# A change to a kernel

A Trainium2 kernel in Tile for eight cores. Each change is traced through the code before it is run; then its result is given, and at the end why.

## The reference

~~~python
import numpy as np
import jax
import jax.numpy as jnp
def _softmax(x, axis=-1):
    return jax.nn.softmax(x, axis=axis)
def _gelu(x):
    return jax.nn.gelu(x, approximate=True)
def _silu(x):
    return jax.nn.silu(x)
def _sigmoid(x):
    return jax.nn.sigmoid(x)
def _layernorm(x, axis=-1, eps=1e-05):
    m = jnp.mean(x, axis=axis, keepdims=True)
    v = jnp.var(x, axis=axis, keepdims=True)
    return (x - m) / jnp.sqrt(v + eps)
def _scatter_add(tgt, idx, src, axis=0):
    return tgt.at[idx].add(src)
def _segment_sum(src, seg, n):
    return jax.ops.segment_sum(src, seg, n)
kernel_name = 'mk_xattn_ffn_d1_seqx_r2_4e8f8d'
def setup_float32(seed: int=0):
    np.random.seed(seed)
    _w = jnp.asarray
    def _rec_inputs():
        import jax
        import jax.numpy as jnp
        _rk = jax.random.key(0)
        x = -0.0002928 + 1 * jax.random.normal(jax.random.fold_in(_rk, 1), (2, 2048, 512), jnp.float32)
        _lenS = 2048 - jax.random.randint(jax.random.fold_in(_rk, 7), (2,), 0, max(1, 2048 // 4) + 1, jnp.int32)
        _lenS2 = 77 - jax.random.randint(jax.random.fold_in(_rk, 8), (2,), 0, max(1, 77 // 4) + 1, jnp.int32)
        _ctx_1024P = jax.random.normal(jax.random.fold_in(_rk, 11), (2, 16, 512), jnp.float32)
        _ctx_1024c = jax.random.dirichlet(jax.random.fold_in(_rk, 511), 0.3 * jnp.ones((16,), jnp.float32), (2, 77))
        _ctx_1024t = jnp.einsum('bsk,bkd->bsd', _ctx_1024c, _ctx_1024P)
        _ctx_1024t = _ctx_1024t * jax.lax.rsqrt(jnp.mean(jnp.square(_ctx_1024t)) + 1e-12) * 0.953939
        ctx_1024 = -1.39393e-06 + 0.999914 * (_ctx_1024t + 0.3 * jax.random.normal(jax.random.fold_in(_rk, 611), (2, 77, 512), jnp.float32))
        return (x, ctx_1024)
    x, ctx_1024 = _rec_inputs()
    def _L0_xattn_setup():
        import jax, jax.numpy as jnp
        import numpy as np
        DIM = 512
        NUM_HEADS = 16
        HEAD_DIM = DIM // NUM_HEADS
        key = jax.random.key(0)
        ks = jax.random.split(key, 11)
        B, N, C = (2, 1024, DIM)
        s = 1.0 / np.sqrt(C)
        inp = {'q': jax.random.normal(ks[0], (B, N, C), jnp.float32), 'k': jax.random.normal(ks[1], (B, N, C), jnp.float32), 'v': jax.random.normal(ks[2], (B, N, C), jnp.float32), 'Wq': jax.random.normal(ks[3], (C, C), jnp.float32) * s, 'bq': jnp.zeros((C,), jnp.float32), 'Wk': jax.random.normal(ks[4], (C, C), jnp.float32) * s, 'bk': jnp.zeros((C,), jnp.float32), 'Wv': jax.random.normal(ks[5], (C, C), jnp.float32) * s, 'bv': jnp.zeros((C,), jnp.float32), 'Wo': jax.random.normal(ks[6], (C, C), jnp.float32) * s, 'bo': jnp.zeros((C,), jnp.float32)}
        return inp
    _L0_xattn_all = _L0_xattn_setup()
    _L0_xattn_in = {k: v for k, v in _L0_xattn_all.items() if k in ('Wq', 'bq', 'Wk', 'bk', 'Wv', 'bv', 'Wo', 'bo')}
    del _L0_xattn_all
    def _L0_ffn_setup():
        import jax, jax.numpy as jnp
        import numpy as np
        QMAX = 127.0
        def _ste_round(v):
            return v + jax.lax.stop_gradient(jnp.round(v) - v)
        def _act_fake_quant(x, clip_factor):
            scale = jax.nn.sigmoid(clip_factor) * jnp.max(jnp.abs(x)) / QMAX
            return jnp.clip(_ste_round(x / scale), -QMAX - 1.0, QMAX) * scale
        def _weight_fake_quant(w):
            scale = jnp.max(jnp.abs(w), axis=1, keepdims=True) / QMAX
            return jnp.clip(_ste_round(w / scale), -QMAX - 1.0, QMAX) * scale
        key = jax.random.key(0)
        k1, k2, k3, k4 = jax.random.split(key, 4)
        B, S, H, I = (8, 4096, 512, 1408)
        return {'x': jax.random.normal(k1, (B, S, H), dtype=jnp.float32), 'clip_x': jnp.full((1,), 4.0, dtype=jnp.float32), 'clip_down': jnp.full((1,), 4.0, dtype=jnp.float32), 'w_gate': jax.random.normal(k2, (I, H), dtype=jnp.float32) * 0.02, 'w_up': jax.random.normal(k3, (I, H), dtype=jnp.float32) * 0.02, 'w_down': jax.random.normal(k4, (H, I), dtype=jnp.float32) * 0.02}
    _L0_ffn_all = _L0_ffn_setup()
    _L0_ffn_in = {k: v for k, v in _L0_ffn_all.items() if k in ('clip_x', 'clip_down', 'w_gate', 'w_up', 'w_down')}
    del _L0_ffn_all
    return {'x': x, 'ctx_1024': ctx_1024, 'L0_xattn_Wq': _L0_xattn_in['Wq'], 'L0_xattn_bq': _L0_xattn_in['bq'], 'L0_xattn_Wk': _L0_xattn_in['Wk'], 'L0_xattn_bk': _L0_xattn_in['bk'], 'L0_xattn_Wv': _L0_xattn_in['Wv'], 'L0_xattn_bv': _L0_xattn_in['bv'], 'L0_xattn_Wo': _L0_xattn_in['Wo'], 'L0_xattn_bo': _L0_xattn_in['bo'], 'L0_ffn_clip_x': _L0_ffn_in['clip_x'], 'L0_ffn_clip_down': _L0_ffn_in['clip_down'], 'L0_ffn_w_gate': _L0_ffn_in['w_gate'], 'L0_ffn_w_up': _L0_ffn_in['w_up'], 'L0_ffn_w_down': _L0_ffn_in['w_down']}
def reference_float32(x, ctx_1024, L0_xattn_Wq, L0_xattn_bq, L0_xattn_Wk, L0_xattn_bk, L0_xattn_Wv, L0_xattn_bv, L0_xattn_Wo, L0_xattn_bo, L0_ffn_clip_x, L0_ffn_clip_down, L0_ffn_w_gate, L0_ffn_w_up, L0_ffn_w_down):
    import jax
    import jax.numpy as jnp
    def _L0_xattn_ref(q, k, v, Wq, bq, Wk, bk, Wv, bv, Wo, bo):
        import jax, jax.numpy as jnp
        import numpy as np
        DIM = 512
        NUM_HEADS = 16
        HEAD_DIM = DIM // NUM_HEADS
        B, Nq, C = q.shape
        Nkv = k.shape[1]
        H, D = (NUM_HEADS, HEAD_DIM)
        qh = (q @ Wq.T + bq).reshape(B, Nq, H, D).transpose(0, 2, 1, 3)
        kh = (k @ Wk.T + bk).reshape(B, Nkv, H, D).transpose(0, 2, 1, 3)
        vh = (v @ Wv.T + bv).reshape(B, Nkv, H, D).transpose(0, 2, 1, 3)
        scale = D ** (-0.5)
        attn = jax.nn.softmax(jnp.einsum('bhqd,bhkd->bhqk', qh, kh) * scale, axis=-1)
        out = jnp.einsum('bhqk,bhkd->bhqd', attn, vh)
        out = out.transpose(0, 2, 1, 3).reshape(B, Nq, C)
        return out @ Wo.T + bo
    def _L0_ffn_ref(x, clip_x, clip_down, w_gate, w_up, w_down):
        import jax, jax.numpy as jnp
        import numpy as np
        QMAX = 127.0
        def _ste_round(v):
            return v + jax.lax.stop_gradient(jnp.round(v) - v)
        def _act_fake_quant(x, clip_factor):
            scale = jax.nn.sigmoid(clip_factor) * jnp.max(jnp.abs(x)) / QMAX
            return jnp.clip(_ste_round(x / scale), -QMAX - 1.0, QMAX) * scale
        def _weight_fake_quant(w):
            scale = jnp.max(jnp.abs(w), axis=1, keepdims=True) / QMAX
            return jnp.clip(_ste_round(w / scale), -QMAX - 1.0, QMAX) * scale
        xq = _act_fake_quant(x, clip_x[0])
        gate = jnp.einsum('bsh,ih->bsi', xq, _weight_fake_quant(w_gate))
        up = jnp.einsum('bsh,ih->bsi', xq, _weight_fake_quant(w_up))
        h = _act_fake_quant(jax.nn.silu(gate) * up, clip_down[0])
        return jnp.einsum('bsi,hi->bsh', h, _weight_fake_quant(w_down))
    x = x + _L0_xattn_ref(_layernorm(x, axis=-1), ctx_1024, ctx_1024, L0_xattn_Wq, L0_xattn_bq, L0_xattn_Wk, L0_xattn_bk, L0_xattn_Wv, L0_xattn_bv, L0_xattn_Wo, L0_xattn_bo)
    x = x + _L0_ffn_ref(_layernorm(x, axis=-1), L0_ffn_clip_x, L0_ffn_clip_down, L0_ffn_w_gate, L0_ffn_w_up, L0_ffn_w_down)
    return x
_drawn_inputs = setup_float32
def setup_float32(seed=0):
    import zlib
    import numpy as np
    out = dict(_drawn_inputs(seed))
    spreads = {'L0_xattn_bq': (0.0, 0.32),
     'L0_xattn_bk': (0.0, 0.8),
     'L0_xattn_bv': (0.0, 0.1),
     'L0_xattn_bo': (0.0, 0.1)}
    factors = {}
    for name, (base, spread) in spreads.items():
        noise = np.random.default_rng([zlib.crc32(name.encode()), seed]).standard_normal(out[name].shape)
        drawn = base * np.exp(spread * noise) if base else spread * noise
        out[name] = jnp.asarray(drawn.astype(out[name].dtype))
    for name, factor in factors.items():
        out[name] = (out[name] * factor).astype(out[name].dtype)
    return out
def setup_inputs():
    return {k: jnp.asarray(v).astype(jnp.bfloat16) for k, v in setup_float32(0).items()}
def reference(**inputs):
    out = reference_float32(**{k: v.astype(jnp.float32) for k, v in inputs.items()})
    return jax.tree.map(lambda v: v.astype(jnp.bfloat16), out)
~~~

## The kernel

This version passes the check below. Lines that stand in the diff are not repeated here, as marked.

~~~python
from contextlib import ExitStack
import concourse.bass as bass
from concourse import mybir
from concourse.libnrt import PhysicalAddress, get_dma_mask_from_physical, logical_to_physical_core_id
from concourse.masks import make_identity
F32 = mybir.dt.float32
BF = mybir.dt.bfloat16
I8 = mybir.dt.int8
ALU = mybir.AluOpType
AF = mybir.ActivationFunctionType
X = mybir.AxisListType.X
ALL = ("core_a", "core_b", "hbm")
G8 = [list(range(8))]
NT = 11
NK = 77
def input_shard_spec():
    s = {"x": ("core_a", ("core_b", "hbm"), None), "ctx_1024": ("core_a", None, None)}
    for n in ("L0_xattn_Wq", "L0_xattn_Wk", "L0_xattn_Wv", "L0_xattn_Wo",
              "L0_ffn_w_gate", "L0_ffn_w_up", "L0_ffn_w_down"):
        s[n] = (ALL, None)
    return s
def kernel(tc, ins, outs):
    nc = tc.nc
    out = outs[0]
    with ExitStack() as es:
        sb = es.enter_context(tc.sbuf_pool(name="sb", bufs=1))
        wk = es.enter_context(tc.sbuf_pool(name="wk", bufs=2))
        es.enter_context(tc.manual_schedule(engines={mybir.EngineType.PE, mybir.EngineType.Activation,
                                                     mybir.EngineType.DVE, mybir.EngineType.Pool}))
# ... lines 30 to 36 stand in the diff
        def PA(shape, dt=F32):
            return ps.tile(shape, dt, name="pa", tag="a", bufs=4)
        def PS2(shape, dt=F32):
            return ps.tile(shape, dt, name="pb", tag="s", bufs=2)
        wA = S("wA", [128, 2, 512], BF)
        xt = S("xt", [128, 4, 512], BF)
        ctx = S("ctx", [NK, 512], BF)
        bqk = S("bqk", [8, 128], BF)
        bvb = S("bvb", [NK, 512], BF)
        bob = S("bob", [128, 512], BF)
        clip = S("clip", [128, 2], BF)
        wgu = S("wgu", [96, 4, 512], BF)
        wdn = S("wdn", [64, 1408], BF)
        xin = ins["x"].rearrange("b (t p) c -> p (b t) c", p=128)
        wg, wu = ins["L0_ffn_w_gate"], ins["L0_ffn_w_up"]
        nc.sync.dma_start(out=wA[0:64, 0], in_=ins["L0_xattn_Wk"][:, :])
# ... lines 53 to 73 stand in the diff
        make_identity(nc, idf[:])
        mh = S("mh", [128, 1])
# ... lines 76 to 87 stand in the diff
        WT = S("WT", [128, 2, 8, 512], BF)
        WKQ = WT[:, 0].rearrange("p r (j c k) -> p k c (r j)", c=4, k=2)
        WVO = WT[:, 1].rearrange("p r (c k j) -> p k c r j", c=4, k=2)
        payG = S("payG", [128, 16, 4, 2, NT], BF)
        payD = S("payD", [128, NT, 64], BF)
        wallG = S("wallG", [128, 8, 1408], BF)
        wallD = S("wallD", [128, 8, NT * 64], BF)
        WGU = wallG[:].rearrange("p r (q c k t) -> p k c t (r q)", q=16, c=4, k=2)
# ... lines 96 to 112 stand in the diff
            mv[t] = sb.tile([128, 3], F32, name=f"mv{dd}{t}")
            rs[t] = sb.tile([128, 2], F32, name=f"rs{dd}{t}")
            nc.vector.bn_stats(out=st[:], in_=src)
            nc.vector.bn_aggr(out=mv[t][:, 0:2], in_=st[:])
            nc.vector.tensor_scalar(out=mv[t][:, 2:3], in0=mv[t][:, 1:2], scalar1=1e-5, scalar2=None, op0=ALU.add)
        def ln_pow(t):
            nc.gpsimd.tensor_tensor(out=rs[t][:, 0:1], in0=mv[t][:, 2:3], in1=mh[:], op=ALU.pow)
        def ln1_norm(t):
            xn[t] = wk.tile([128, 512], BF, name="xn", bufs=4)
            nc.vector.tensor_scalar(out=xn[t][:], in0=xt[:, t], scalar1=mv[t][:, 0:1], scalar2=rs[t][:, 0:1],
                                    op0=ALU.subtract, op1=ALU.mult)
        def ln1_tr(t):
            p = PA([128, 4, 128], BF)
            for c in range(4):
                nc.tensor.transpose(p[:, c], xn[t][:, c * 128:(c + 1) * 128], idb[:])
            nc.scalar.copy(out=xnT[:, :, t * 128:(t + 1) * 128], in_=p[:])
        def watt(s):
            p = PA([128, 4, 128], BF)
            for c in range(4):
                nc.tensor.transpose(p[:, c], wA[:, s, c * 128:(c + 1) * 128], idb[:])
            if s == 0:
                nc.scalar.copy(out=payA[:, 0].rearrange("p (j c k) -> p c k j", c=4, k=2),
                               in_=p[:].rearrange("p c (k j) -> p c k j", k=2))
            else:
                nc.scalar.copy(out=payA[:, 1], in_=p[:].rearrange("p c f -> p (c f)"))
        def amax_w(s):
            n = 96 if s % 2 == 0 else 80
            nc.vector.tensor_reduce(out=amx[0:n, s:s + 1], in_=wgu[0:n, s], axis=X, op=ALU.max,
                                    apply_absolute_value=True)
        def inv_w(a, b):
            nc.vector.tensor_scalar(out=scl[:, a:b], in0=amx[:, a:b], scalar1=1.0 / 127.0, scalar2=None, op0=ALU.mult)
            nc.vector.reciprocal(out=winv[:, a:b], in_=scl[:, a:b])
        w8, wq = {}, {}
        def quant_w(s):
            n = 96 if s % 2 == 0 else 80
            w8[s] = wk.tile([96, 512], I8, name="w8")
            wq[s] = wk.tile([96, 512], BF, name="wq")
            nc.scalar.activation(out=w8[s][0:n], in_=wgu[0:n, s], func=AF.Copy, scale=winv[0:n, s:s + 1])
            nc.gpsimd.tensor_copy(out=wq[s][0:n], in_=w8[s][0:n])
        def tr_w(s):
            n = 96 if s % 2 == 0 else 80
            T0, nT = (0, 6) if s % 2 == 0 else (6, 5)
# ... lines 155 to 244 stand in the diff
            nc.vector.tensor_copy(out=nmaxT[:, t * 128:(t + 1) * 128], in_=p[:])
        eT = {}
        def scores(hf, dp):
# ... lines 248 to 373 stand in the diff
            m = S(name + "m", [128, 1])
            nc.vector.reduce_max(out=m[:], in_=col, axis=X)
            p = PA([128, 128])
            nc.tensor.matmul(p[:], lhsT=m[:].to_broadcast([128, 128]), rhs=idf[:], start=True, stop=True)
            m2 = S(name + "m2", [128, 1])
            nc.vector.reduce_max(out=m2[:], in_=p[:], axis=X)
            inc = cc.remote_dma_broadcast_einops(al[:], m2[:], remote_sem=cc.sems[5 + which],
                                                 repeat="R p f -> S p (R f)")
            cc.wait_inc(cc.sems[5 + which], inc, acquire=[al[:]])
            sc = S(name + "sc", [128, 1])
            iv = S(name + "iv", [128, 1])
            nc.vector.reduce_max(out=sc[:], in_=al[:], axis=X)
            nc.vector.tensor_scalar(out=sc[:], in0=sc[:], scalar1=kc[:, which:which + 1], scalar2=None, op0=ALU.mult)
            nc.vector.reciprocal(out=iv[:], in_=sc[:])
            return sc, iv
        sx, ix = global_scale(am2[:], 0, xal, "gx")
        xq = S("xq", [128, 4, 512], BF)
        x8 = [wk.tile([128, 512], I8, name="x8", bufs=4) for c in range(4)]
        for c in (1, 3):
            nc.scalar.activation(out=x8[c][:], in_=xT[c // 2][:, c % 2], func=AF.Copy, scale=ix[:])
        nc.vector.tensor_scalar(out=x8[0][:], in0=xT[0][:, 0], scalar1=ix[:], scalar2=None, op0=ALU.mult)
        nc.vector.tensor_copy(out=xq[:, 0], in_=x8[0][:])
        nc.vector.tensor_copy(out=xq[:, 1], in_=x8[1][:])
# ... lines 397 to 410 stand in the diff
            for k, pp in ((0, pg), (1, pu)):
                for c in range(4):
                    nc.tensor.matmul(pp[:], lhsT=WGU[:, k, c, T], rhs=xq[:, c], start=(c == 0), stop=(c == 3))
            sg = wk.tile([128, 512], F32, name="sg")
            nc.scalar.activation(out=sg[:], in_=pg[:], func=AF.Silu, scale=gsc[:, T, 0:1])
            nc.vector.scalar_tensor_tensor(out=hT[:, :, T], in0=pu[:].rearrange("p (t r) -> p t r", t=4),
                                           scalar=gsc[:, T, 1:2], in1=sg[:].rearrange("p (t r) -> p t r", t=4),
# ... lines 418 to 430 stand in the diff
        big = lt.tile([128, 8, 4, 512], BF, name="big")
        hq, h8 = {}, {}
        def quant_h(t):
            h8[t] = wk.tile([128, NT, 128], I8, name="h8")
            hq[t] = wk.tile([128, NT, 128], BF, name="hq")
            nc.vector.tensor_scalar(out=h8[t][:, 0:4], in0=hT[:, t, 0:4], scalar1=ih[:], scalar2=None, op0=ALU.mult)
            for a, b in ((4, 8), (8, 11)):
                nc.scalar.activation(out=h8[t][:, a:b], in_=hT[:, t, a:b], func=AF.Copy, scale=ih[:])
            for a, b in ((0, 4), (4, 8), (8, 11)):
                nc.vector.tensor_copy(out=hq[t][:, a:b], in_=h8[t][:, a:b])
        def down(t):
            for hf in range(2):
                cols = slice(hf * 256, hf * 256 + 256)
                p = PA([128, 256])
                for T in range(NT):
                    nc.tensor.matmul(p[:], lhsT=hq[t][:, T], rhs=WDN[:, T, 4 * hf:4 * hf + 4],
                                     start=(T == 0), stop=(T == NT - 1))
                yt = wk.tile([128, 256], F32, name="yt")
                nc.vector.tensor_tensor(out=yt[:], in0=p[:], in1=swh[:, cols], op=ALU.mult)
                nc.vector.tensor_tensor(out=y[:, t, cols], in0=yt[:], in1=x1[:, t, cols], op=ALU.add)
        quant_h(0)
        nc.vector.tensor_scalar(out=swh[:], in0=swd[:], scalar1=sh[:], scalar2=None, op0=ALU.mult)
        quant_h(1)
        down(0)
        quant_h(2)
        down(1)
        quant_h(3)
        down(2)
        down(3)
        ov = out.rearrange("b (r t p) (h c) -> t h p (b r) c", t=4, p=128, h=2)
        bv = big[:].rearrange("p r t (h c) -> p r t h c", h=2)
        yv = y[:].rearrange("p t (h c) -> p t h c", h=2)
        with tc.collective(replica_groups=G8, shared_outs=[big[:]], sems=8) as c2:
            for arm in tc.SwitchCoreId([mybir.EngineType.Pool, mybir.EngineType.SP], n=256):
                base = arm.logical - arm.logical % 8
                rank = arm.logical % 8
                def phys(r):
                    return PhysicalAddress.from_phys(
                        logical_to_physical_core_id((base % 128) + r, (arm.logical // 128) % 4, trn_type="TRN2"))
                tgt = phys(0)
                mask = get_dma_mask_from_physical(arm.pa.phys, tgt.phys)
                for i in range(8):
                    c2.remote_dma(bv[:, rank, i // 2, i % 2], yv[:, i // 2, i % 2], remote_sem=c2.sems[i],
                                  pid=tgt.pnc, routing_id=tgt.rid, dma_engine_mask=mask)
                if rank == 0:
                    tot = sum(bin(get_dma_mask_from_physical(phys(r).phys, tgt.phys)).count("1") for r in range(8))
                    for i in range(8):
                        c2.wait_inc(c2.sems[i], tot, acquire=[bv[:, :, i // 2, i % 2]])
                    for i in range(8):
                        nc.sync.dma_start(out=ov[i // 2, i % 2], in_=bv[:, :, i // 2, i % 2])
~~~

## The check

Each version is built for the chip and then run in the instruction-level simulator with its race detector on. The run must end, and the outputs must be finite and agree with the reference within bounds. A version can fail by a data race, a semaphore race, a deadlock, NaN or inf, wrong values, a read of memory that it has not written, or a refusal by the build. The simulator fills memory that was never written with NaN and refuses most reads of bytes that still belong to an earlier tile. Tile gives a tile its slot at its first write; tiles of one tag take their slots in the order in which the code first writes them, while other ready work may be reordered; a deadlock over slots is found when the kernel is built.

## Change 1, to the kernel above

~~~diff
--- before.py
+++ after.py
@@ -30,7 +30,7 @@
         ps = es.enter_context(tc.psum_pool(name="ps", bufs=4))
         ea = ExitStack()
         at = ea.enter_context(tc.sbuf_pool(name="at", bufs=1))
-        attn = {"wA", "ctx", "payA", "WT", "xnT", "QT", "kbd", "V", "nmax", "nmaxT", "oT", "ctxT", "bvb", "bob", "xt",
+        attn = {"wA", "ctx", "payA", "WT", "xnT", "QT", "kT", "Vx", "nmax", "nmaxT", "ctxT", "bvb", "bob", "xt",
                 "sel"}
         def S(name, shape, dt=F32):
             return (at if name in attn else sb).tile(shape, dt, name=name)
@@ -53,21 +53,22 @@
         nc.scalar.dma_start(out=wA[64:128, 0], in_=ins["L0_xattn_Wq"][:, :])
         nc.sync.dma_start(out=xt[:, 0], in_=xin[:, 0])
         nc.scalar.dma_start(out=xt[:, 1], in_=xin[:, 1])
+        nc.scalar.preload_act_table(AF.Exp)
         nc.sync.dma_start(out=wA[0:64, 1], in_=ins["L0_xattn_Wv"][:, :])
-        nc.scalar.dma_start(out=wA[64:128, 1], in_=ins["L0_xattn_Wo"][:, :])
+        nc.sync.dma_start(out=wA[64:128, 1], in_=ins["L0_xattn_Wo"][:, :])
         nc.sync.dma_start(out=xt[:, 2:4], in_=xin[:, 2:4])
+        nc.sync.dma_start(out=ctx[:], in_=ins["ctx_1024"][0, :, :])
+        nc.sync.dma_start(out=bqk[0:4], in_=ins["L0_xattn_bq"].rearrange("(t p) -> t p", p=128))
+        nc.sync.dma_start(out=bqk[4:8], in_=ins["L0_xattn_bk"].rearrange("(t p) -> t p", p=128))
         nc.sync.dma_start(out=wgu[:, 0], in_=wg[0:96, :])
         nc.sync.dma_start(out=wgu[0:80, 1], in_=wg[96:176, :])
         nc.sync.dma_start(out=wgu[:, 2], in_=wu[0:96, :])
         nc.sync.dma_start(out=wgu[0:80, 3], in_=wu[96:176, :])
-        nc.sync.dma_start(out=wdn[:], in_=ins["L0_ffn_w_down"][:, :])
-        nc.sync.dma_start(out=ctx[:], in_=ins["ctx_1024"][0, :, :])
-        nc.sync.dma_start(out=bqk[0:4], in_=ins["L0_xattn_bq"].rearrange("(t p) -> t p", p=128))
-        nc.sync.dma_start(out=bqk[4:8], in_=ins["L0_xattn_bk"].rearrange("(t p) -> t p", p=128))
         nc.sync.dma_start(out=bvb[:], in_=ins["L0_xattn_bv"][:].partition_broadcast(NK))
         nc.sync.dma_start(out=bob[:], in_=ins["L0_xattn_bo"][:].partition_broadcast(128))
         nc.sync.dma_start(out=clip[:, 0:1], in_=ins["L0_ffn_clip_x"][:].partition_broadcast(128))
         nc.sync.dma_start(out=clip[:, 1:2], in_=ins["L0_ffn_clip_down"][:].partition_broadcast(128))
+        nc.sync.dma_start(out=wdn[:], in_=ins["L0_ffn_w_down"][:, :])
         idf = S("idf", [128, 128])
         idb = S("idb", [128, 128], BF)
         make_identity(nc, idb[:])
@@ -76,12 +77,14 @@
         nc.vector.memset(mh[:], -0.5)
         amx = S("amx", [128, 8])
         nc.vector.memset(amx[:], 1.0)
-        kbd = S("kbd", [128, 4, 4 * NK], BF)
-        nc.vector.memset(kbd[:], 0.0)
         nmax = S("nmax", [128, 4, 4, 32], BF)
         nc.vector.memset(nmax[:], 0.0)
-        onesb = S("onesb", [NK, 32], BF)
-        nc.vector.memset(onesb[:], 1.0)
+        onesf = S("onesf", [1, 128])
+        nc.vector.memset(onesf[:], 1.0)
+        Vx = S("Vx", [NK, 16, 33], BF)
+        nc.vector.memset(Vx[:], 1.0)
+        warm = S("warm", [128, 512], BF)
+        nc.vector.memset(warm[:], 0.0)
         selr = S("selr", [128, 4])
         sel = S("sel", [128, 4, NK], BF)
         payA = S("payA", [128, 2, 512], BF)
@@ -96,17 +99,20 @@
         WDN = wallD[:].rearrange("p r (t c) -> p t r c", t=NT)
         sct = S("sct", [8, 16, 8])
         sca = S("sca", [8, 8, 128])
+        sdt = S("sdt", [1, 64])
+        sda = S("sda", [1, 8, 64])
         xal = S("xal", [128, 8])
         hal = S("hal", [128, 8])
         cx = ExitStack()
         cc = cx.enter_context(tc.collective(
-            replica_groups=G8, shared_outs=[WT[:, 0], WT[:, 1], sca[:], wallG[:], wallD[:], xal[:], hal[:]], sems=7))
+            replica_groups=G8, shared_outs=[WT[:, 0], WT[:, 1], sca[:], wallG[:], wallD[:], xal[:], hal[:], sda[:]], sems=8))
         def bcast(i, dst, src):
             return cc.remote_dma_broadcast_einops(dst, src, remote_sem=cc.sems[i], repeat="R p f -> S p R f")
         xnT = S("xnT", [128, 4, 512], BF)
         xb = S("xb", [128, 4, 512])
         scl = S("scl", [128, 8])
         winv = S("winv", [128, 8])
+        nc.vector.memset(scl[:], 1.0)
         mv, rs, xn = {}, {}, {}
         def ln_stats(t, src, dd):
             st = wk.tile([128, 6], F32, name="st")
@@ -155,90 +161,58 @@
             p = PA([128, 4, 96], BF)
             for c in range(4):
                 nc.tensor.transpose(p[:, c, 0:n], wq[s][0:n, c * 128:(c + 1) * 128], idb[0:n, 0:n])
-            nc.vector.tensor_copy(out=payG[:, :, :, s // 2, T0:T0 + nT].rearrange("p q c t -> p c t q"),
-                                  in_=p[:, :, 0:n].rearrange("p c (t q) -> p c t q", q=16))
-        watt(0)
-        ln_stats(0, xt[:, 0], "a")
-        ln_pow(0)
-        i0 = bcast(0, WT[:, 0], payA[:, 0])
-        watt(1)
-        ln_stats(1, xt[:, 1], "a")
-        ln_pow(1)
-        i1 = bcast(1, WT[:, 1], payA[:, 1])
-        ln1_norm(0)
-        ln1_tr(0)
-        ln_stats(2, xt[:, 2], "a")
-        ln_pow(2)
-        ln1_norm(1)
-        ln1_tr(1)
-        ln_stats(3, xt[:, 3], "a")
-        ln_pow(3)
-        ln1_norm(2)
-        ln1_tr(2)
-        amax_w(0)
-        ln1_norm(3)
-        ln1_tr(3)
-        amax_w(1)
-        inv_w(0, 2)
-        quant_w(0)
-        quant_w(1)
-        amax_w(2)
-        amax_w(3)
-        inv_w(2, 4)
-        quant_w(2)
-        tr_w(0)
-        quant_w(3)
-        tr_w(1)
-        nc.vector.tensor_reduce(out=amx[0:64, 4:5], in_=wdn[:], axis=X, op=ALU.max, apply_absolute_value=True)
-        inv_w(4, 8)
-        wd8 = S("wd8", [64, 1408], I8)
-        wdq = S("wdq", [64, NT, 128], BF)
-        nc.scalar.activation(out=wd8[:], in_=wdn[:], func=AF.Copy, scale=winv[0:64, 4:5])
-        tr_w(2)
-        tr_w(3)
-        nc.gpsimd.tensor_copy(out=wdq[:].rearrange("p t (r q) -> p r t q", r=8),
-                              in_=wd8[:].rearrange("p (r t q) -> p r t q", r=8, t=NT))
-        cc.wait_inc(cc.sems[0], i0, acquire=[WT[:, 0]])
-        cc.wait_inc(cc.sems[1], i1, acquire=[WT[:, 1]])
+            nc.scalar.copy(out=payG[:, :, :, s // 2, T0:T0 + nT].rearrange("p q c t -> p c t q"),
+                           in_=p[:, :, 0:n].rearrange("p c (t q) -> p c t q", q=16))
+        def warm_pe(n):
+            p = PS2([128, 2, 512])
+            for i in range(n):
+                nc.tensor.matmul(p[:, 0], lhsT=idb[:], rhs=warm[:], start=True, stop=True)
         bcol = S("bcol", [128, 8])
-        p = PA([128, 8], BF)
-        nc.tensor.transpose(p[:], bqk[:], idb[0:8, 0:8])
-        nc.vector.tensor_copy(out=bcol[:], in_=p[:])
         ctxT = S("ctxT", [128, 4, NK], BF)
-        p = PA([128, 4, NK + 1], BF)
-        for c in range(4):
-            nc.tensor.transpose(p[:, c, 0:NK], ctx[:, c * 128:(c + 1) * 128], idb[0:NK, 0:NK])
-        nc.vector.tensor_copy(out=ctxT[:], in_=p[:, :, 0:NK])
-        nc.vector.reduce_sum(out=selr[:], in_=idf[:].rearrange("p (g j) -> p j g", j=32)[:, 0:4, :], axis=X)
-        nc.vector.tensor_copy(out=sel[:], in_=selr[:].unsqueeze(2).to_broadcast([128, 4, NK]))
-        p = PA([128, 4, NK])
-        for d in range(4):
-            for c in range(4):
-                nc.tensor.matmul(p[:, d], lhsT=WKQ[:, 0, c, d * 128:(d + 1) * 128], rhs=ctxT[:, c],
-                                 start=(c == 0), stop=(c == 3))
-        for g in range(4):
-            r = slice(32 * g, 32 * g + 32)
-            nc.vector.tensor_tensor(out=kbd[r, :, g * NK:(g + 1) * NK], in0=p[r],
-                                    in1=bcol[r, 4:8].unsqueeze(2).to_broadcast([32, 4, NK]), op=ALU.add)
+        kT = S("kT", [128, 4, NK], BF)
         QT = S("QT", [128, 4, 512], BF)
-        for d in range(4):
-            p = PA([128, 512])
-            for c in range(4):
-                nc.tensor.matmul(p[:], lhsT=WKQ[:, 1, c, d * 128:(d + 1) * 128], rhs=xnT[:, c],
-                                 start=(c == 0), stop=(c == 3))
-            nc.scalar.activation(out=QT[:, d], in_=p[:], func=AF.Identity, bias=bcol[:, d:d + 1], scale=1.0)
         ec = S("ec", [128, 2])
         kc = S("kc", [128, 2])
-        nc.scalar.activation(out=ec[:], in_=clip[:], func=AF.Exp, scale=-1.0)
         nmaxT = S("nmaxT", [128, 512], BF)
-        oT = S("oT", [128, 4, 512], BF)
-        V = S("V", [NK, 512], BF)
+        def bias_cols():
+            p = PA([128, 8], BF)
+            nc.tensor.transpose(p[:], bqk[:], idb[0:8, 0:8])
+            nc.vector.tensor_copy(out=bcol[:], in_=p[:])
+        def ctx_tr():
+            p = PA([128, 4, NK + 1], BF)
+            for c in range(4):
+                nc.tensor.transpose(p[:, c, 0:NK], ctx[:, c * 128:(c + 1) * 128], idb[0:NK, 0:NK])
+            nc.vector.tensor_copy(out=ctxT[:], in_=p[:, :, 0:NK])
+        def k_proj():
+            p = PA([128, 4, NK])
+            for d in range(4):
+                for c in range(4):
+                    nc.tensor.matmul(p[:, d], lhsT=WKQ[:, 0, c, d * 128:(d + 1) * 128], rhs=ctxT[:, c],
+                                     start=(c == 0), stop=(c == 3))
+            nc.vector.tensor_tensor(out=kT[:], in0=p[:], in1=bcol[:, 4:8].unsqueeze(2).to_broadcast([128, 4, NK]),
+                                    op=ALU.add)
+        def v_proj():
+            p = PA([NK, 512])
+            for c in range(4):
+                nc.tensor.matmul(p[:], lhsT=ctxT[:, c], rhs=WVO[:, 0, c], start=(c == 0), stop=(c == 3))
+            nc.vector.tensor_tensor(out=Vx[:, :, 0:32], in0=p[:].rearrange("k (h d) -> k h d", d=32),
+                                    in1=bvb[:].rearrange("k (h d) -> k h d", d=32), op=ALU.add)
+        def q_proj(hf):
+            rows = slice(hf * 256, hf * 256 + 256)
+            for d in range(4):
+                p = PA([128, 256])
+                for c in range(4):
+                    nc.tensor.matmul(p[:], lhsT=WKQ[:, 1, c, d * 128:(d + 1) * 128], rhs=xnT[:, c, rows],
+                                     start=(c == 0), stop=(c == 3))
+                nc.scalar.activation(out=QT[:, d, rows], in_=p[:], func=AF.Identity, bias=bcol[:, d:d + 1], scale=1.0)
         def row_max(t):
-            for d in range(4):
+            for g in range(4):
+                r = slice(32 * g, 32 * g + 32)
                 p = PA([128, 4, NK])
-                nc.tensor.matmul(p[:].rearrange("p g k -> p (g k)"), lhsT=QT[:, d, t * 128:(t + 1) * 128],
-                                 rhs=kbd[:, d], start=True, stop=True)
-                nc.vector.tensor_reduce(out=nmax[:, t, :, d], in_=p[:], axis=X, op=ALU.max, negate=True)
+                for d in range(4):
+                    nc.tensor.matmul(p[:, d], lhsT=QT[r, d, t * 128:(t + 1) * 128], rhs=kT[r, d],
+                                     start=True, stop=True)
+                nc.vector.tensor_reduce(out=nmax[:, t, g, 0:4], in_=p[:], axis=X, op=ALU.max, negate=True)
         def max_tr(t):
             p = PA([128, 128], BF)
             nc.tensor.transpose(p[:], nmax[:, t].rearrange("p g j -> p (g j)"), idb[:])
@@ -248,126 +222,176 @@
             rows = slice(hf * 256, hf * 256 + 256)
             sp = [PS2([NK, 2, 2, 256]) for _ in range(2)]
             eT[hf, dp] = [wk.tile([NK, 2, 2, 256], BF, name=f"eT{i}") for i in range(2)]
-            for dd in range(2):
-                d = 2 * dp + dd
-                for g in range(4):
-                    r = slice(32 * g, 32 * g + 32)
-                    nc.tensor.matmul(sp[g // 2][:, g % 2, dd], lhsT=kbd[r, d, g * NK:(g + 1) * NK],
-                                     rhs=QT[r, d, rows], start=True, stop=False)
-                for g in range(4):
-                    r = slice(32 * g, 32 * g + 32)
-                    nc.tensor.matmul(sp[g // 2][:, g % 2, dd], lhsT=sel[r, d], rhs=nmaxT[r, rows],
-                                     start=False, stop=True)
             for i in range(2):
+                for dd in range(2):
+                    d = 2 * dp + dd
+                    for g in (2 * i, 2 * i + 1):
+                        r = slice(32 * g, 32 * g + 32)
+                        nc.tensor.matmul(sp[i][:, g % 2, dd], lhsT=kT[r, d], rhs=QT[r, d, rows],
+                                         start=True, stop=False)
+                    for g in (2 * i, 2 * i + 1):
+                        r = slice(32 * g, 32 * g + 32)
+                        nc.tensor.matmul(sp[i][:, g % 2, dd], lhsT=sel[r, d], rhs=nmaxT[r, rows],
+                                         start=False, stop=True)
                 nc.scalar.activation(out=eT[hf, dp][i][:], in_=sp[i][:], func=AF.Exp, scale=float(32 ** -0.5))
-        def attend(hf, dp):
-            rows = slice(hf * 256, hf * 256 + 256)
-            av = PA([128, 2, 256])
-            sm = PA([128, 2, 256])
-            for dd in range(2):
-                d = 2 * dp + dd
-                for g in range(4):
-                    r = slice(32 * g, 32 * g + 32)
-                    e = eT[hf, dp][g // 2]
-                    nc.tensor.matmul(sm[r, dd], lhsT=onesb[:], rhs=e[:, g % 2, dd],
-                                     start=True, stop=True, tile_position=(0, 32 * g))
-            for dd in range(2):
-                d = 2 * dp + dd
-                for g in range(4):
-                    r = slice(32 * g, 32 * g + 32)
-                    e = eT[hf, dp][g // 2]
-                    h = 4 * d + g
-                    nc.tensor.matmul(av[r, dd], lhsT=V[:, h * 32:h * 32 + 32], rhs=e[:, g % 2, dd],
-                                     start=True, stop=True, tile_position=(0, 32 * g))
-            rec = wk.tile([128, 2, 256], F32, name="rec")
-            nc.vector.reciprocal(out=rec[:], in_=sm[:])
-            nc.vector.tensor_tensor(out=oT[:, 2 * dp:2 * dp + 2, rows], in0=av[:], in1=rec[:], op=ALU.mult)
+        o = {}
+        def attend(t, dp):
+            p = PA([128, 8, 33])
+            if dp == 0:
+                o[t] = wk.tile([128, 16, 32], BF, name="o")
+            for hh in range(8):
+                dd, g = hh // 4, hh % 4
+                e = eT[t // 2, dp][g // 2]
+                nc.tensor.matmul(p[:, hh], lhsT=e[:, g % 2, dd, (t % 2) * 128:(t % 2) * 128 + 128],
+                                 rhs=Vx[:, 8 * dp + hh], start=True, stop=True)
+            rec = wk.tile([128, 8], F32, name="rec")
+            nc.vector.reciprocal(out=rec[:], in_=p[:, :, 32])
+            nc.vector.tensor_tensor(out=o[t][:, 8 * dp:8 * dp + 8], in0=p[:, :, 0:32],
+                                    in1=rec[:].unsqueeze(2).to_broadcast([128, 8, 32]), op=ALU.mult)
+        oT = {}
+        def o_tr(t):
+            p = PA([128, 4, 128], BF)
+            of = o[t][:].rearrange("p h d -> p (h d)")
+            for c in range(4):
+                nc.tensor.transpose(p[:, c], of[:, c * 128:(c + 1) * 128], idb[:])
+            oT[t] = wk.tile([128, 4, 128], BF, name="oT")
+            nc.scalar.copy(out=oT[t][:], in_=p[:])
         x1 = S("x1", [128, 4, 512])
         am2 = S("am2", [128, 4])
         xn2 = {}
+        junk = S("junk", [128, 512], BF)
         def wo(t):
             p = PA([128, 512])
             for d in range(4):
-                nc.tensor.matmul(p[:], lhsT=oT[:, d, t * 128:(t + 1) * 128], rhs=WVO[:, 1, d],
-                                 start=(d == 0), stop=(d == 3))
-            nc.vector.tensor_tensor(out=x1[:, t], in0=p[:], in1=xb[:, t], op=ALU.add)
-            ln_stats(t, x1[:, t], "b")
-            ln_pow(t)
-        def ln2(t, on_act):
+                nc.tensor.matmul(p[:], lhsT=oT[t][:, d], rhs=WVO[:, 1, d], start=(d == 0), stop=(d == 3))
+            m = S(f"m{t}", [128, 6])
+            mv[t] = m
+            nc.vector.scalar_tensor_tensor(out=x1[:, t], in0=p[:], scalar=1.0, in1=xb[:, t],
+                                           op0=ALU.mult, op1=ALU.add, accum_out=m[:, 0:1])
+            nc.scalar.activation(out=junk[:], in_=x1[:, t], func=AF.Square, accum_out=m[:, 1:2])
+        def ln2(t):
+            m = mv[t]
+            nc.vector.tensor_scalar(out=m[:, 2:3], in0=m[:, 0:1], scalar1=1.0 / 512.0, scalar2=None, op0=ALU.mult)
+            nc.vector.tensor_tensor(out=m[:, 5:6], in0=m[:, 2:3], in1=m[:, 2:3], op=ALU.mult)
+            nc.vector.tensor_scalar(out=m[:, 5:6], in0=m[:, 5:6], scalar1=-1.0, scalar2=1e-5, op0=ALU.mult,
+                                    op1=ALU.add)
+            nc.vector.scalar_tensor_tensor(out=m[:, 3:4], in0=m[:, 1:2], scalar=1.0 / 512.0, in1=m[:, 5:6],
+                                           op0=ALU.mult, op1=ALU.add)
+            nc.gpsimd.tensor_tensor(out=m[:, 4:5], in0=m[:, 3:4], in1=mh[:], op=ALU.pow)
             xn2[t] = wk.tile([128, 512], F32, name="xn2", bufs=4)
-            if on_act:
-                nc.vector.scalar_tensor_tensor(out=rs[t][:, 1:2], in0=mv[t][:, 0:1], scalar=-1.0, in1=rs[t][:, 0:1],
-                                               op0=ALU.mult, op1=ALU.mult)
-                nc.scalar.activation(out=xn2[t][:], in_=x1[:, t], func=AF.Identity, scale=rs[t][:, 0:1],
-                                     bias=rs[t][:, 1:2])
-            else:
-                nc.vector.tensor_scalar(out=xn2[t][:], in0=x1[:, t], scalar1=mv[t][:, 0:1], scalar2=rs[t][:, 0:1],
-                                        op0=ALU.subtract, op1=ALU.mult)
+            nc.vector.scalar_tensor_tensor(out=m[:, 5:6], in0=m[:, 2:3], scalar=-1.0, in1=m[:, 4:5],
+                                           op0=ALU.mult, op1=ALU.mult)
+            nc.scalar.activation(out=xn2[t][:], in_=x1[:, t], func=AF.Identity, scale=m[:, 4:5], bias=m[:, 5:6])
         def ln2_max(t):
             nc.vector.tensor_reduce(out=am2[:, t:t + 1], in_=xn2[t][:], axis=X, op=ALU.max,
                                     apply_absolute_value=True)
+        watt(0)
+        ln_stats(0, xt[:, 0], "a")
+        ln_pow(0)
+        i0 = bcast(0, WT[:, 0], payA[:, 0])
+        watt(1)
+        ln_stats(1, xt[:, 1], "a")
+        ln_pow(1)
+        ln1_norm(0)
+        ln1_tr(0)
+        ln_stats(2, xt[:, 2], "a")
+        ln_pow(2)
+        i1 = bcast(1, WT[:, 1], payA[:, 1])
+        ln1_norm(1)
+        ln1_tr(1)
+        bias_cols()
+        ctx_tr()
+        warm_pe(7)
+        ln_stats(3, xt[:, 3], "a")
+        ln_pow(3)
+        ln1_norm(2)
+        cc.wait_inc(cc.sems[0], i0, acquire=[WT[:, 0]])
+        cc.wait_inc(cc.sems[1], i1, acquire=[WT[:, 1]])
+        nc.vector.reduce_sum(out=selr[:], in_=idf[:].rearrange("p (g j) -> p j g", j=32)[:, 0:4, :], axis=X)
+        k_proj()
+        q_proj(0)
+        ln1_norm(3)
+        ln1_tr(2)
+        ln1_tr(3)
+        nc.vector.tensor_copy(out=sel[:], in_=selr[:].unsqueeze(2).to_broadcast([128, 4, NK]))
+        amax_w(0)
+        amax_w(1)
+        inv_w(0, 2)
         row_max(0)
-        p = PA([NK, 512])
-        for c in range(4):
-            nc.tensor.matmul(p[:], lhsT=ctxT[:, c], rhs=WVO[:, 0, c], start=(c == 0), stop=(c == 3))
-        nc.vector.tensor_tensor(out=V[:], in0=p[:], in1=bvb[:], op=ALU.add)
+        q_proj(1)
+        quant_w(0)
+        quant_w(1)
+        amax_w(2)
         row_max(1)
         max_tr(0)
         max_tr(1)
-        p = PA([128, NT, 64], BF)
-        for T in range(NT):
-            nc.tensor.transpose(p[:, T], wdq[:, T], idb[0:64, 0:64])
-        nc.vector.tensor_copy(out=payD[:], in_=p[:])
+        scores(0, 0)
+        amax_w(3)
+        inv_w(2, 4)
+        quant_w(2)
+        quant_w(3)
+        tr_w(0)
+        tr_w(1)
+        row_max(2)
+        v_proj()
+        scores(0, 1)
+        tr_w(2)
+        tr_w(3)
         p = PA([8, 128])
         nc.tensor.transpose(p[:], scl[:], idf[:])
         nc.vector.tensor_copy(out=sct[:].rearrange("s q t -> s t q"), in_=p[:].rearrange("s (t q) -> s t q", q=16))
         i2 = bcast(2, sca[:], sct[:].rearrange("s q t -> s (q t)"))
         i3 = bcast(3, wallG[:], payG[:].rearrange("p q c k t -> p (q c k t)"))
-        i4 = bcast(4, wallD[:], payD[:].rearrange("p t c -> p (t c)"))
         for t in range(4):
             nc.gpsimd.tensor_tensor(out=xb[:, t], in0=xt[:, t], in1=bob[:], op=ALU.add)
-        scores(0, 0)
-        row_max(2)
-        scores(0, 1)
-        attend(0, 0)
         row_max(3)
         max_tr(2)
         max_tr(3)
+        attend(0, 0)
+        attend(1, 0)
         scores(1, 0)
         attend(0, 1)
+        o_tr(0)
+        attend(1, 1)
+        o_tr(1)
         scores(1, 1)
         wo(0)
         wo(1)
-        ln2(0, False)
+        attend(2, 0)
+        attend(3, 0)
+        ln2(0)
+        ln2(1)
+        nc.scalar.activation(out=ec[:], in_=clip[:], func=AF.Exp, scale=-1.0)
+        nc.vector.tensor_scalar(out=ec[:], in0=ec[:], scalar1=1.0, scalar2=None, op0=ALU.add)
+        nc.vector.reciprocal(out=ec[:], in_=ec[:])
+        nc.vector.tensor_scalar(out=kc[:], in0=ec[:], scalar1=1.0 / 127.0, scalar2=None, op0=ALU.mult)
+        attend(2, 1)
+        o_tr(2)
+        attend(3, 1)
+        o_tr(3)
         ln2_max(0)
-        ln2(1, False)
         ln2_max(1)
-        attend(1, 0)
+        xT = [PS2([128, 2, 512]) for _ in range(2)]
+        def tr2(t):
+            for c in range(4):
+                nc.tensor.transpose(xT[c // 2][:, c % 2, t * 128:(t + 1) * 128], xn2[t][:, c * 128:(c + 1) * 128],
+                                    idf[:])
+        wo(2)
+        wo(3)
+        tr2(0)
+        tr2(1)
         cc.wait_inc(cc.sems[2], i2, acquire=[sca[:]])
         scol = S("scol", [128, NT, 2])
         p = PA([128, NT, 2])
         for T in range(NT):
-            s, o = (0, T) if T < 6 else (1, T - 6)
-            nc.tensor.matmul(p[:, T], lhsT=sca[:].rearrange("s r (q t) -> s t (r q)", t=8)[:, o],
+            s, k = (0, T) if T < 6 else (1, T - 6)
+            nc.tensor.matmul(p[:, T], lhsT=sca[:].rearrange("s r (q t) -> s t (r q)", t=8)[:, k],
                              rhs=idf[0:8, s:s + 3:2], start=True, stop=True)
-        nc.vector.tensor_copy(out=scol[:], in_=p[:])
-        nc.vector.tensor_scalar(out=ec[:], in0=ec[:], scalar1=1.0, scalar2=None, op0=ALU.add)
-        nc.vector.reciprocal(out=ec[:], in_=ec[:])
-        nc.vector.tensor_scalar(out=kc[:], in0=ec[:], scalar1=1.0 / 127.0, scalar2=None, op0=ALU.mult)
-        attend(1, 1)
-        xT = [PS2([128, 2, 512]) for _ in range(2)]
-        def tr2(t):
-            for c in range(4):
-                nc.tensor.transpose(xT[c // 2][:, c % 2, t * 128:(t + 1) * 128], xn2[t][:, c * 128:(c + 1) * 128],
-                                    idf[:])
-        tr2(0)
-        tr2(1)
-        wo(2)
-        wo(3)
-        ln2(2, True)
-        ln2(3, True)
+        ln2(2)
+        ln2(3)
         ln2_max(2)
         ln2_max(3)
+        nc.scalar.copy(out=scol[:], in_=p[:])
         tr2(2)
         tr2(3)
         def global_scale(col, which, al, name):
@@ -397,14 +421,18 @@
         nc.vector.tensor_scalar(out=x8[2][:], in0=xT[1][:, 0], scalar1=ix[:], scalar2=None, op0=ALU.mult)
         nc.vector.tensor_copy(out=xq[:, 2], in_=x8[2][:])
         nc.vector.tensor_copy(out=xq[:, 3], in_=x8[3][:])
+        nc.scalar.preload_act_table(AF.Silu)
         gsc = S("gsc", [128, NT, 2])
         nc.vector.tensor_scalar(out=gsc[:], in0=scol[:], scalar1=sx[:], scalar2=None, op0=ALU.mult)
         cc.wait_inc(cc.sems[3], i3, acquire=[wallG[:]])
-        cc.wait_inc(cc.sems[4], i4, acquire=[wallD[:]])
         ea.close()
         lt = es.enter_context(tc.sbuf_pool(name="lt", bufs=1, reuse_waits="tile"))
         hT = lt.tile([128, 4, NT, 128], F32, name="hT")
         am3 = S("am3", [128, NT])
+        wd8 = S("wd8", [64, 1408], I8)
+        wdq = S("wdq", [64, NT, 128], BF)
+        swd = S("swd", [128, 512])
+        inc = {}
         for T in range(NT):
             pg = PA([128, 512])
             pu = PA([128, 512])
@@ -418,13 +446,32 @@
                                            op0=ALU.mult, op1=ALU.mult)
             nc.vector.tensor_reduce(out=am3[:, T:T + 1], in_=hT[:, :, T], axis=mybir.AxisListType.XY, op=ALU.max,
                                     apply_absolute_value=True)
+            if T < 2:
+                nc.vector.tensor_reduce(out=amx[0:64, 4 + T:5 + T], in_=wdn[:, T * 704:T * 704 + 704], axis=X,
+                                        op=ALU.max, apply_absolute_value=True)
             if T == 1:
-                swd = S("swd", [128, 512])
+                nc.vector.tensor_tensor(out=amx[0:64, 4:5], in0=amx[0:64, 4:5], in1=amx[0:64, 5:6], op=ALU.max)
+                inv_w(4, 5)
+                nc.scalar.activation(out=wd8[:], in_=wdn[:], func=AF.Copy, scale=winv[0:64, 4:5])
+                nc.gpsimd.tensor_copy(out=wdq[:].rearrange("p t (r q) -> p r t q", r=8),
+                                      in_=wd8[:].rearrange("p (r t q) -> p r t q", r=8, t=NT))
+            if T == 4:
+                p = PS2([128, NT, 64], BF)
+                for k in range(NT):
+                    nc.tensor.transpose(p[:, k], wdq[:, k], idb[0:64, 0:64])
+                nc.scalar.copy(out=payD[:], in_=p[:])
+                p = PS2([1, 64])
+                nc.tensor.transpose(p[:], scl[0:64, 4:5], idf[0:64, 0:64])
+                nc.scalar.copy(out=sdt[:], in_=p[:])
+                inc[7] = bcast(7, sda[:], sdt[:])
+                inc[4] = bcast(4, wallD[:], payD[:].rearrange("p t c -> p (t c)"))
+            if T == 8:
+                cc.wait_inc(cc.sems[7], inc[7], acquire=[sda[:]])
                 p = PS2([128, 512])
-                nc.tensor.matmul(p[:], lhsT=idf[0:8, 4:5].to_broadcast([8, 128]),
-                                 rhs=sca[:].rearrange("s r (q t) -> s r t q", t=8)[:, :, 0:4], start=True, stop=True)
+                nc.tensor.matmul(p[:], lhsT=onesf[:], rhs=sda[:].rearrange("o r c -> o (r c)"), start=True, stop=True)
                 nc.scalar.copy(out=swd[:], in_=p[:])
         sh, ih = global_scale(am3[:], 1, hal, "gh")
+        cc.wait_inc(cc.sems[4], inc[4], acquire=[wallD[:]])
         cx.close()
         swh = S("swh", [128, 512])
         y = S("y", [128, 4, 512], BF)
~~~

### Trace

1. Hunks in order.
- The `attn` set drops `kbd`, `V`, `oT` and gains `kT`, `Vx`.
- Loads: `ctx`, `bqk` earlier, `wdn` last, Wo on sync, an Exp table preload.
- Constants: `onesf`, `Vx` (1.0), `warm`; `onesb` and `kbd` go.
- Collective: `sda` added to `shared_outs`, `sems=8`; `scl` memset to 1.0.
- `tr_w` evacuates on ScalarE; `warm_pe` writes a tag "s" tile; K, V and Q projections become functions; `row_max` uses 32-row slices.
- `scores` is ordered by `i`; `attend(t, dp)` uses `Vx`; `o_tr`, `oT[t]`, and `wo`/`ln2` with accumulated sums.
- The main order is rewritten; `scol` is evacuated by ScalarE.
- Silu preload; w_down quantisation moves into the T loop; sems 7 and 4 are waited later.

2. `row_max` banks. For each g, `p = PA([128, 4, NK])` is 1232 bytes, one bank, and the four matmuls read `QT[r, d, ...]` and `kT[r, d]` with r = 32g. All four d share row tile g. The Trainium skill (PSUM) says different row tiles must not write one bank at once. Could g=0 and g=1 share one? Each g takes a new PA tile, with four slots, and g=0 of the next t reuses a slot only after the DVE `tensor_reduce` has read it. Distinct banks; closed by the `p = PA(...)` inside the g loop.

3. `row_max` values. The reduce over X leaves [128, 4], indexed by d, into `nmax[:, t, g, 0:4]`. After `max_tr`, partition 32g+d holds head 4d+g. `sel[r, d]` is 1 where p%32 == d, so it picks that row. Columns 4..31 hold the memset 0.0, so no NaN reaches the product.

4. `scores`. `sp[i]` is [77, 2, 2, 256] fp32, 4096 bytes; `g % 2` steps 2048 bytes, one bank. For i=0, g=0 and 1 use separate banks; for i=1, g=2 and 3 do. Each bank sees one row tile. In a bank the order is kT dd=0 start, sel dd=0 add, kT dd=1 start, sel dd=1 add. The start for dd=1 clears bits after the dd=0 group has ended, so no partial sum is lost.

5. `warm_pe(7)` writes `p[:, 0]` seven times and nothing reads it. Do later row-tiled writes collide with it? Matmuls complete in program order, and `k_proj` and `q_proj`, whose ScalarE and DVE results feed `scores`, come after it on PE. `warm` is memset and `idb` is built before. Closed.

6. `attend`. `p` is 8*33*4 = 1056 bytes. hh = 4dd+g, so `8 * dp + hh` = 4(2dp+dd)+g, the head held in `eT[.., dp][g // 2][:, g % 2, dd]`. Query columns are `(t % 2) * 128` of half `t // 2`: t=0 half 0 columns 0..127, t=3 half 1 columns 128..255. Column 32 of `Vx` stays 1.0, since `v_proj` writes only `0:32`, so `p[:, :, 32]` is the sum of exponentials. `v_proj` precedes the first `attend`. Every matmul has start=True and none accumulates.

7. `o_tr`. Flattened o has channel h*32+d, and chunk c covers channels 128c..128c+127, matching `WVO[:, 1, d]`. Transposes are 128 wide, an even length.

8. Slots of "eT0"/"eT1", bufs 2. (0,0) and (0,1) take both; `scores(1, 0)` follows `attend(0, 0)` and `attend(1, 0)`, the last readers of (0,0); `scores(1, 1)` follows `attend(0, 1)` and `attend(1, 1)`. `o`: `o[2]` is first written after `o_tr(0)`. `oT[2]` after `wo(0)`. No cycle.

9. Slots of "wq", bufs 2. `quant_w(2)` and `quant_w(3)` both precede `tr_w(0)` in code. Pool's copy into `wq[2]` waits for PE's `tr_w(0)`. Does `tr_w(0)` wait on anything behind that copy? PE before it runs `row_max(1)`, `max_tr`, `scores(0, 0)`, needing only DVE and ScalarE work. ScalarE's `w8[2]` and `w8[3]` need Pool copies 0 and 1, which are ahead. DVE has `amax_w(3)` and `inv_w(2, 4)`, with no Pool input. So `tr_w(0)` runs, Pool copy 2 follows, then `tr_w(1)` frees copy 3. Each engine is in code order and no loop of waits forms.

10. PSUM tag "a". The `scol` tile is read by `nc.scalar.copy` after `ln2(3)`; between them no PA tile is taken. In the T loop `pg`, `pu` take two per trip of four. Tag "s": `xT` is freed by the `x8` readers before T==4 takes two tiles and T==8 one. 4 + 2*2 = 8 banks.

11. Projection order. `q_proj(0)` reads `xnT` rows 0..255, written by `ln1_tr(0)` and `(1)` before it; `q_proj(1)` follows `ln1_tr(3)`. `row_max(0)` uses rows 0..127. `max_tr(0)`, `(1)` precede `scores(0, 0)`; `(2)`, `(3)` precede `scores(1, 0)`. `k_proj` follows both waits and `ctx_tr`.

12. `scl`. The early transpose reads eight columns while only 0..3 are computed. Without a fill, NaN in column 4 would spread through the zero entries of `idf[0:8, s:s + 3:2]`; `nc.vector.memset(scl[:], 1.0)` closes that. `amx` is memset too.

13. LayerNorm 2. m0 = sum of x1, m1 = sum of squares, m2 = mean, m5 = -mean²+1e-5, m3 = m1/512+m5, m4 = m3^-0.5, m5 = -mean*m4; xn2 = x1*m4+m5. Algebra agrees with the reference. The accumulators are fp32; `junk` is bf16 but is not summed from memory. `scalar_tensor_tensor` has one PSUM tensor input. Whether it takes `accum_out` in this form is a builder matter on which the Trainium skill does not decide; an accumulator output as such exists.

14. w_down. T=0 reduces columns 0..703 into amx 4, T=1 columns 704..1407 into amx 5, then the max goes to amx 4, and `inv_w(4, 5)` writes `scl` and `winv` column 4. `wd8`, `wdq` follow on ScalarE and Pool. At T==4 `p` is 11*64*2 = 1408 bytes, in one bank. `scl[0:64, 4:5]` transposes to [1, 64]; `sda` gathers [1, 8, 64]. At T==8 `onesf` (K=1, M=128) spreads 512 scales; channel r*64+c matches WDN's order.

15. Semaphores. Indices are 0..4, `5 + which` = 5, 6, and 7; `sems=8` covers them. Each has one broadcast and one wait. `sda` is waited before its matmul, `wallD` before `cx.close()` and `down`. The sends are ahead of their waits on every core, so ranks cannot block each other.

16. Space: about 87 KiB for `sb` with small tiles, 44 KiB for `wk`, 54 KiB for `lt` (`hT` 22528 + `big` 32768 bytes, more than `at`): near 185 KiB, below 208 KiB. `xt` and `bob` are read by Pool before `ea.close()`.

17. ScalarE `tr_w` copy: partition plus three free dims (c, t, q), fp32-free PSUM read of bf16 into SBUF; 96 = 6*16 and 80 = 5*16. Legal by the PSUM read rule. `preload_act_table` only chooses a set.

18. Weighing: no certain fault. The riskiest accesses are the row-tiled `row_max` writes, closed by one PA tile per g, and the `wq` slots, closed by PE's independence of Pool copy 2. What remains is the acceptance of `accum_out` and of the one-partition broadcast. The forecast is a pass.

Verdict before the run: it passes the check (chance of passing: 82 in 100).

### Result

The version passed the check.

## Why change 1 passed

A near version produced NaN or inf:

~~~text
concourse.bass_interp.WorkerFailure: Worker process crashed during simulation: 1 (exit code 1), 2 (exit code 1), 3 (exit code 1), 4 (exit code 1), 6 (exit code 1), 7 (exit code 1), 8 (exit code 1)
Worker 1 raised bass_rust.NonfiniteError: pa_527 has 512 nan elements, 50%
(The other workers' errors are in this exception's `raised`, and on stderr.)
~~~

From that version to this one:

~~~diff
--- before.py
+++ after.py
@@ -113,4 +113,5 @@
         scl = S("scl", [128, 8])
         winv = S("winv", [128, 8])
+        nc.vector.memset(scl[:], 1.0)
         mv, rs, xn = {}, {}, {}
         def ln_stats(t, src, dd):
~~~

The place most likely to break is the early transpose of the whole `scl` tile, `nc.tensor.transpose(p[:], scl[:], idf[:])`. By then only `inv_w(0, 2)` and `inv_w(2, 4)` have run, so columns 4 to 7 have no computed value. Before the change, `inv_w(4, 8)` filled them ahead of this transpose. The change moves the w_down scale into the T loop as `inv_w(4, 5)`, and nothing computes columns 5 to 7 any more.

`nc.vector.memset(scl[:], 1.0)` keeps the read finite. It writes all eight columns on VectorE before either `inv_w`, and the later `inv_w(4, 5)` replaces column 4 before `scl[0:64, 4:5]` is sent.

The near version differs by that memset alone. Its message, `pa_527 has 512 nan elements, 50%`, fits `p = PA([8, 128])`: 1024 elements, of which the four rows from columns 4 to 7 hold 4 * 128 = 512. The message does not name the tile's source line, but the code leaves no other match: the only other `pa` tile of 1024 elements, in `bias_cols`, reads `bqk` and not `scl`, and the `scol` tile `PA([128, NT, 2])` has 2816.

The deciding rule comes from the checker's description: memory never written holds NaN. The operand in the code is all eight columns, although `scol` selects only 0 to 3.

On a chip. No chip run of this version is shown, and a pass in the simulator leaves that open.

The trace in hindsight. The forecast was right. Step 12 decided it: it saw that the transpose "reads eight columns while only 0..3 are computed" and named the closing memset. It followed the NaN only to the later `scol` matmul, and only from column 4; the near version failed already at the read of the transpose's output `p`, with columns 4 to 7 all unwritten. Step 18 ranked `row_max` and the `wq` slots as riskiest and left this place out.

Recounted: 1232, 1056, 1408 and 4096 bytes, 8 PSUM banks, and about 185 KiB of SBUF.

Step 13 left `accum_out` on `scalar_tensor_tensor` to the builder, and step 18 kept that and the one-partition broadcast open. The pass settles both for build and simulator.

To carry over. When a change delays or narrows the computation of some columns of a tile, check each earlier read of the whole tile, a transpose included, for a line that writes every column first, even if later code selects only the computed ones.
